# A change to a kernel

A Trainium2 kernel in Tile for eight cores. Each change is traced through the code before it is run; then its result is given, and at the end why.

## The reference

~~~python
import numpy as np
import jax
import jax.numpy as jnp
def _softmax(x, axis=-1):
    return jax.nn.softmax(x, axis=axis)
def _gelu(x):
    return jax.nn.gelu(x, approximate=True)
def _silu(x):
    return jax.nn.silu(x)
def _sigmoid(x):
    return jax.nn.sigmoid(x)
def _layernorm(x, axis=-1, eps=1e-05):
    m = jnp.mean(x, axis=axis, keepdims=True)
    v = jnp.var(x, axis=axis, keepdims=True)
    return (x - m) / jnp.sqrt(v + eps)
def _scatter_add(tgt, idx, src, axis=0):
    return tgt.at[idx].add(src)
def _segment_sum(src, seg, n):
    return jax.ops.segment_sum(src, seg, n)
kernel_name = 'mk_macaron_d1_jaxref_r4_5ff95c'
def setup_float32(seed: int=0):
    np.random.seed(seed)
    _w = jnp.asarray
    def _L0_attn_setup():
        import jax, jax.numpy as jnp
        import numpy as np
        CHUNK = 32
        key = jax.random.key(0)
        ks = jax.random.split(key, 7)
        B, T, D = (4, 2048, 256)
        s = 1.0 / np.sqrt(D)
        return {'x': jax.random.normal(ks[0], (B, T, D), jnp.float32), 'W_q': jax.random.normal(ks[1], (D, D), jnp.float32) * s, 'W_k': jax.random.normal(ks[2], (D, D), jnp.float32) * s, 'W_v': jax.random.normal(ks[3], (D, D), jnp.float32) * s, 'W_g': jax.random.normal(ks[4], (D, D), jnp.float32) * s, 'W_o': jax.random.normal(ks[5], (D, D), jnp.float32) * s, 'log_decay': jax.random.normal(ks[6], (D,), jnp.float32) * 0.1}
    _L0_attn_in = _L0_attn_setup()
    def _L0_ffn_setup():
        import jax, jax.numpy as jnp
        import numpy as np
        B, N, D = (4, 1024, 256)
        E, S, F = (16, 64, 512)
        DO = 256
        EPS = 1e-05
        def _layernorm(x, g, b):
            mu = jnp.mean(x, axis=-1, keepdims=True)
            var = jnp.mean(jnp.square(x - mu), axis=-1, keepdims=True)
            return (x - mu) * jax.lax.rsqrt(var + EPS) * g + b
        key = jax.random.key(0)
        ks = jax.random.split(key, 8)
        d = {'x': jax.random.normal(ks[0], (B, N, D), dtype=jnp.float32), 'norm_g': jnp.ones((D,), jnp.float32), 'norm_b': jnp.zeros((D,), jnp.float32), 'slot_g': jnp.ones((D,), jnp.float32), 'slot_b': jnp.zeros((D,), jnp.float32), 'scale': jnp.ones((1,), jnp.float32), 'slot_embeds': jax.random.normal(ks[1], (E, S, D), jnp.float32) / np.sqrt(D), 'Wg': jax.random.normal(ks[2], (E, D, F), jnp.float32) * np.sqrt(2.0 / (D + F)), 'bg': jnp.zeros((E, F), jnp.float32), 'Wu': jax.random.normal(ks[3], (E, D, F), jnp.float32) * np.sqrt(2.0 / (D + F)), 'bu': jnp.zeros((E, F), jnp.float32), 'Wd': jax.random.normal(ks[4], (E, F, DO), jnp.float32) * np.sqrt(2.0 / (F + DO)), 'bd': jnp.zeros((E, DO), jnp.float32)}
        return d
    _L0_ffn_in = _L0_ffn_setup()
    _d = {'L0_attn_x': _L0_attn_in['x'], 'L0_attn_W_q': _L0_attn_in['W_q'], 'L0_attn_W_k': _L0_attn_in['W_k'], 'L0_attn_W_v': _L0_attn_in['W_v'], 'L0_attn_W_g': _L0_attn_in['W_g'], 'L0_attn_W_o': _L0_attn_in['W_o'], 'L0_attn_log_decay': _L0_attn_in['log_decay'], 'L0_ffn_norm_g': _L0_ffn_in['norm_g'], 'L0_ffn_norm_b': _L0_ffn_in['norm_b'], 'L0_ffn_slot_g': _L0_ffn_in['slot_g'], 'L0_ffn_slot_b': _L0_ffn_in['slot_b'], 'L0_ffn_scale': _L0_ffn_in['scale'], 'L0_ffn_slot_embeds': _L0_ffn_in['slot_embeds'], 'L0_ffn_Wg': _L0_ffn_in['Wg'], 'L0_ffn_bg': _L0_ffn_in['bg'], 'L0_ffn_Wu': _L0_ffn_in['Wu'], 'L0_ffn_bu': _L0_ffn_in['bu'], 'L0_ffn_Wd': _L0_ffn_in['Wd'], 'L0_ffn_bd': _L0_ffn_in['bd']}
    _x0 = _d['L0_attn_x']
    _d['L0_attn_x'] = jax.random.normal(jax.random.fold_in(jax.random.key(0), 1), (4, 2048, 256), dtype=_x0.dtype)
    del _x0
    return _d
def reference_float32(L0_attn_x, L0_attn_W_q, L0_attn_W_k, L0_attn_W_v, L0_attn_W_g, L0_attn_W_o, L0_attn_log_decay, L0_ffn_norm_g, L0_ffn_norm_b, L0_ffn_slot_g, L0_ffn_slot_b, L0_ffn_scale, L0_ffn_slot_embeds, L0_ffn_Wg, L0_ffn_bg, L0_ffn_Wu, L0_ffn_bu, L0_ffn_Wd, L0_ffn_bd):
    def _L0_attn_ref(x, W_q, W_k, W_v, W_g, W_o, log_decay):
        import jax, jax.numpy as jnp
        import numpy as np
        CHUNK = 32
        B, T, D = x.shape
        C = CHUNK
        nc = T // C
        Q = x @ W_q.T
        K = x @ W_k.T
        V = x @ W_v.T
        decay = jax.lax.stop_gradient(jax.nn.sigmoid(log_decay[0]))
        pos = jnp.arange(C, dtype=x.dtype)
        diff = pos[:, None] - pos[None, :]
        mask = jnp.where(diff >= 0, decay ** diff, jnp.zeros((), x.dtype))
        Qc = Q.reshape(B, nc, C, D)
        Kc = K.reshape(B, nc, C, D)
        Vc = V.reshape(B, nc, C, D)
        S = jnp.einsum('bncd,bnkd->bnck', Qc, Kc) * mask
        O = jnp.einsum('bnck,bnkd->bncd', S, Vc).reshape(B, T, D)
        gate = jax.nn.sigmoid(x @ W_g.T)
        out = gate * O @ W_o.T + x
        return out
    def _L0_ffn_ref(x, norm_g, norm_b, slot_g, slot_b, scale, slot_embeds, Wg, bg, Wu, bu, Wd, bd):
        import jax, jax.numpy as jnp
        import numpy as np
        B, N, D = (4, 1024, 256)
        E, S, F = (16, 64, 512)
        DO = 256
        EPS = 1e-05
        def _layernorm(x, g, b):
            mu = jnp.mean(x, axis=-1, keepdims=True)
            var = jnp.mean(jnp.square(x - mu), axis=-1, keepdims=True)
            return (x - mu) * jax.lax.rsqrt(var + EPS) * g + b
        x = _layernorm(x, norm_g, norm_b)
        se = _layernorm(slot_embeds, slot_g, slot_b) * scale
        logits = jnp.einsum('bnd,esd->bnes', x, se)
        dispatch = jax.nn.softmax(logits, axis=1)
        combine = jax.nn.softmax(logits.reshape(x.shape[0], x.shape[1], -1), axis=-1)
        slots = jnp.einsum('bnd,bnes->besd', x, dispatch)
        gate = jax.nn.gelu(jnp.einsum('besd,edf->besf', slots, Wg) + bg[None, :, None, :], approximate=False)
        up = jnp.einsum('besd,edf->besf', slots, Wu) + bu[None, :, None, :]
        eout = jnp.einsum('besf,efo->beso', gate * up, Wd) + bd[None, :, None, :]
        eout = eout.reshape(eout.shape[0], -1, eout.shape[-1])
        return jnp.einsum('bns,bso->bno', combine, eout)
    x = L0_attn_x
    x = x + 0.5 * _L0_ffn_ref(_layernorm(x, axis=-1), L0_ffn_norm_g, L0_ffn_norm_b, L0_ffn_slot_g, L0_ffn_slot_b, L0_ffn_scale, L0_ffn_slot_embeds, L0_ffn_Wg, L0_ffn_bg, L0_ffn_Wu, L0_ffn_bu, L0_ffn_Wd, L0_ffn_bd)
    x = x + _L0_attn_ref(_layernorm(x, axis=-1), L0_attn_W_q, L0_attn_W_k, L0_attn_W_v, L0_attn_W_g, L0_attn_W_o, L0_attn_log_decay)
    x = x + 0.5 * _L0_ffn_ref(_layernorm(x, axis=-1), L0_ffn_norm_g, L0_ffn_norm_b, L0_ffn_slot_g, L0_ffn_slot_b, L0_ffn_scale, L0_ffn_slot_embeds, L0_ffn_Wg, L0_ffn_bg, L0_ffn_Wu, L0_ffn_bu, L0_ffn_Wd, L0_ffn_bd)
    return x
_drawn_inputs = setup_float32
def setup_float32(seed=0):
    import zlib
    import numpy as np
    out = dict(_drawn_inputs(seed))
    spreads = {'L0_ffn_norm_g': (1.0, 0.2),
     'L0_ffn_norm_b': (0.0, 0.1),
     'L0_ffn_slot_g': (1.0, 0.2),
     'L0_ffn_slot_b': (0.0, 0.1),
     'L0_ffn_bg': (0.0, 0.1),
     'L0_ffn_bu': (0.0, 0.1),
     'L0_ffn_bd': (0.0, 0.1)}
    factors = {}
    for name, (base, spread) in spreads.items():
        noise = np.random.default_rng([zlib.crc32(name.encode()), seed]).standard_normal(out[name].shape)
        drawn = base * np.exp(spread * noise) if base else spread * noise
        out[name] = jnp.asarray(drawn.astype(out[name].dtype))
    for name, factor in factors.items():
        out[name] = (out[name] * factor).astype(out[name].dtype)
    return out
def setup_inputs():
    return {k: jnp.asarray(v).astype(jnp.bfloat16) for k, v in setup_float32(0).items()}
def reference(**inputs):
    out = reference_float32(**{k: v.astype(jnp.float32) for k, v in inputs.items()})
    return jax.tree.map(lambda v: v.astype(jnp.bfloat16), out)
~~~

## The kernel

This version passes the check below.

~~~python
import concourse.bass as bass
import numpy as np
from contextlib import contextmanager
import concourse.tile as tile
from concourse import mybir
from concourse.libnrt import get_dma_mask_from_physical, logical_to_physical_core_id
from concourse.libnrt import PhysicalAddress
ACT = mybir.ActivationFunctionType
OP = mybir.AluOpType
AX = mybir.AxisListType
F32 = mybir.dt.float32
BF = mybir.dt.bfloat16
ENG = mybir.EngineType
D = 256
NT = 8
EPS = 1e-5
HOP = 0.16
NCH = 8
def input_shard_spec():
    ab = ("core_a", "core_b")
    return {
        "L0_attn_x": (ab, "hbm", None),
        "L0_ffn_Wg": ("hbm", None, None),
        "L0_ffn_Wu": ("hbm", None, None),
        "L0_ffn_Wd": ("hbm", None, None),
        "L0_ffn_bg": ("hbm", None),
        "L0_ffn_bu": ("hbm", None),
        "L0_ffn_bd": ("hbm", None),
    }
def _peer(arm, rank):
    base = arm.logical - arm.logical % 8
    phys = logical_to_physical_core_id(base + rank, arm.node_id_4)
    pa = PhysicalAddress.from_phys(phys)
    mask = get_dma_mask_from_physical(arm.pa.phys, phys)
    return dict(pid=pa.pnc, routing_id=pa.rid, dma_engine_mask=mask)
class _Op:
    __slots__ = ("eng", "fn", "dur", "lat", "deps", "idx", "start", "end", "prio", "succ")
def _is_ap(v):
    return hasattr(v, "tensor") and hasattr(v, "ap") and hasattr(v, "offset")
def _bytes(ap):
    if "dram" in str(ap.space).lower():
        return None
    dims = list(ap.ap)
    sz = mybir.dt.size(ap.dtype)
    p0 = ap.start_partition()
    np_ = dims[0][1]
    pstep = dims[0][0]
    off = ap.offset % pstep if pstep else ap.offset
    idx = np.zeros(1, dtype=np.int64)
    for st, n in dims[1:]:
        idx = (idx[:, None] + st * np.arange(n)[None, :]).reshape(-1)
    idx = np.unique(idx + off) * sz // 2
    if sz == 4:
        idx = np.concatenate([idx, idx + 1])
    return ap.tensor.name, p0 // 32, (p0 + np_ - 1) // 32, idx
class _Eng:
    def __init__(self, rec, name, real):
        self._r, self._n, self._e = rec, name, real
    def __getattr__(self, m):
        real = getattr(self._e, m)
        def call(*a, **k):
            self._r.record(self._n, m, real, a, k)
        return call
class _Rec:
    def __init__(self, tc):
        nc = tc.nc
        self.tc = tc
        self.ops = []
        self.last = {}
        self._grp = None
        self.V = _Eng(self, "DVE", nc.vector)
        self.S = _Eng(self, "ACT", nc.scalar)
        self.P = _Eng(self, "POOL", nc.gpsimd)
        self.T = _Eng(self, "PE", nc.tensor)
        self.Y = _Eng(self, "SP", nc.sync)
    def _state(self, name):
        if name not in self.last:
            self.last[name] = ({}, {})
        return self.last[name]
    def _touch(self, op, ap, write):
        b = _bytes(ap)
        if b is None:
            return
        name, q0, q1, idx = b
        wr, rd = self._state(name)
        for q in range(q0, q1 + 1):
            for g in set((idx // 2).tolist()):
                key = (q, g)
                if key in wr:
                    op.deps.add(wr[key])
                if write:
                    for r in rd.get(key, ()):
                        op.deps.add(r)
                    wr[key] = op.idx
                    rd[key] = []
                else:
                    rd.setdefault(key, []).append(op.idx)
    def op(self, eng, fn, reads=(), writes=(), dur=0.1, lat=0.0):
        o = _Op()
        o.eng, o.fn, o.dur, o.lat = eng, fn, dur, lat
        o.deps, o.idx, o.succ = set(), len(self.ops), []
        self.ops.append(o)
        for r in reads:
            self._touch(o, r, False)
        for w in writes:
            self._touch(o, w, True)
        o.deps.discard(o.idx)
        return o
    def record(self, eng, m, real, a, k):
        outs, reads = [], []
        if "out" in k:
            outs.append(k["out"])
            rest = list(a)
        else:
            outs.append(a[0])
            rest = list(a[1:])
        for kk, v in k.items():
            if kk == "out":
                continue
            if kk == "accum_out":
                outs.append(v)
            else:
                rest.append(v)
        reads = [r for r in rest if _is_ap(r)]
        n = outs[0].free_size()
        lat = 0.0
        if m == "dma_start":
            dur, lat = 0.57, 2.2 + outs[0].nbytes() / 330e3
        elif eng == "PE":
            dur = max(n, 48) / 1950.0 + 0.003
            lat = 0.06
        elif eng == "ACT":
            dur = (n + (61 if "psum" in str(reads[0].space).lower() else 112)) / 1200.0
            if "accum_out" in k:
                dur += 0.093
        elif eng == "DVE":
            i0 = reads[0] if reads else outs[0]
            if m in ("bn_stats", "tensor_tensor_reduce", "tensor_reduce"):
                n = max(n, i0.free_size())
            ps = any("psum" in str(x.space).lower() for x in reads[:2] + outs[:1])
            bf = all(mybir.dt.size(x.dtype) == 2 for x in reads[:1] + outs[:1])
            f = 1.0
            if bf and not ps:
                f = 0.5 if m.startswith("tensor_tensor") and m == "tensor_tensor" else 1.0
                if m in ("tensor_copy", "tensor_scalar"):
                    f = 0.25
            dur = (64 + n * f) / 960.0 + (0.06 if "accum_out" in k else 0.0)
            if any(_is_ap(v) for kk, v in k.items() if kk == "scalar") or \
                    any(_is_ap(v) for v in a[2:4] if m in ("tensor_scalar",)):
                dur += 0.05
            lat = 0.05
        else:
            if m == "tensor_tensor":
                dur = 0.09 + n * 2.1 / 1000.0
                if k.get("op") == OP.pow:
                    dur = 0.3 + 0.19 * n
            elif m in ("tensor_scalar",):
                dur = 0.1 + n * 1.2 / 1000.0
            else:
                dur = 0.1 + n / 1000.0
        if self._grp is not None and eng == "PE":
            self._grp.append((lambda: real(*a, **k), reads, outs, dur, lat))
            return
        self.op(eng, lambda: real(*a, **k), reads, outs, dur, lat)
    @contextmanager
    def group(self):
        self._grp = []
        yield
        g, self._grp = self._grp, None
        def go():
            for c in g:
                c[0]()
        self.op("PE", go, [r for c in g for r in c[1]], [w for c in g for w in c[2]],
                sum(c[3] for c in g), g[-1][4])
    def schedule(self):
        ops = self.ops
        for o in ops:
            for d in o.deps:
                ops[d].succ.append(o.idx)
        for o in reversed(ops):
            best = 0.0
            for s in o.succ:
                t = ops[s]
                hop = 0.0 if (t.eng == o.eng and o.eng == "PE") else HOP
                best = max(best, hop + o.lat + t.prio)
            o.prio = o.dur + best
        free = {}
        left = [len(o.deps) for o in ops]
        avail = {}
        ready = {}
        for o in ops:
            if not left[o.idx]:
                ready.setdefault(o.eng, []).append((0.0, o.idx))
        done = 0
        order = []
        dma = 0.0
        while done < len(ops):
            best = None
            for e, lst in ready.items():
                if not lst:
                    continue
                f = free.get(e, 0.0)
                t = max(f, min(r for r, _ in lst))
                if best is None or t < best[0]:
                    best = (t, e)
            t, e = best
            lst = ready[e]
            cand = [(-ops[i].prio, i, r) for r, i in lst if r <= t + 1e-9]
            _, i, r = min(cand)
            lst.remove((r, i))
            o = ops[i]
            o.start, o.end = t, t + o.dur
            free[e] = o.end
            order.append(i)
            done += 1
            for s in o.succ:
                q = ops[s]
                hop = 0.0 if (q.eng == o.eng and o.eng == "PE") else HOP + o.lat
                avail[s] = max(avail.get(s, 0.0), o.end + hop)
                left[s] -= 1
                if not left[s]:
                    ready.setdefault(q.eng, []).append((avail[s], s))
        self.est = max(o.end for o in ops)
        return order
    def run(self):
        order = self.schedule()
        E = ENG
        with self.tc.manual_schedule(engines={E.PE, E.Activation, E.DVE, E.Pool, E.SP}):
            for i in order:
                self.ops[i].fn()
def kernel(tc, ins, outs):
    with tc.sbuf_pool(name="const", bufs=1) as cp, \
         tc.psum_pool(name="ps", bufs=1) as pp:
        _body(tc, ins, outs, cp, pp)
def _body(tc, ins, outs, cp, pp):
    nc = tc.nc
    ins = {k: v[:] for k, v in ins.items()}
    out = outs[0][:]
    slsend = [cp.tile([128, 4, 130], mybir.dt.int32, name="slsend")] * 2
    slrecv = [cp.tile([128, 4, 130], mybir.dt.int32, name=f"slrecv{k}") for k in range(2)]
    eown = [cp.tile([128, 4, 256], BF, name="eown")] * 2
    erecv = [cp.tile([128, 4, 256], BF, name=f"erecv{k}") for k in range(2)]
    orecv = cp.tile([128, NCH, 7, NT // NCH, 256], BF, name="orecv")
    osend = cp.tile([128, NT, D], BF, name="sb")
    wTh = [cp.tile([128, 516], mybir.dt.int32, name=f"wTh{k}") for k in range(2)]
    with tc.collective(
        replica_groups=[list(range(8))],
        shared_outs=[t[:] for t in slrecv + erecv] + [orecv[:], wTh[0][:]],
        sems=7 + NCH,
    ) as cc:
        R = _Rec(tc)
        _main(tc, nc, R, ins, out, cp, pp, cc, list(cc.sems),
              slsend, slrecv, eown, erecv, orecv, osend, wTh)
        R.run()
def _main(tc, nc, R, ins, out, cp, pp, cc, sems, slsend, slrecv, eown, erecv, orecv, osend, wTh):
    V, S, P, T, Y = R.V, R.S, R.P, R.T, R.Y
    rots = {}
    def rot(name, shape, dt, n):
        if name not in rots:
            rots[name] = [[cp.tile(shape, dt, name=f"{name}{k}") for k in range(n)], 0]
        r = rots[name]
        r[1] += 1
        return r[0][(r[1] - 1) % n]
    def const(name, shape, dt):
        return cp.tile(shape, dt, name=name)
    ps = pp.tile([128, 8, 512], F32, name="ps")
    def bank(b, lo=0, hi=512):
        return ps[:, b, lo:hi]
    def bank2(b):
        return ps[:, b:b + 2, :].rearrange("p b c -> p (b c)")
    def bankh(b, lo=0, hi=1024):
        return ps[:, b, :].bitcast(BF)[:, lo:hi]
    qn = {}
    def quarter(b):
        q = qn.get(b, 0)
        qn[b] = q + 1
        return bankh(b, (q % 4) * 256, (q % 4) * 256 + 256)
    def swap(dst, src, sem):
        box = {}
        def send():
            for arm in tc.SwitchCoreId([ENG.Pool], n=128):
                rank = arm.logical % 8
                to = _peer(arm, rank ^ 1)
                cc.remote_dma(dst, src, remote_sem=sem, **to)
                box["inc"] = bin(to["dma_engine_mask"]).count("1")
        def wait():
            cc.wait_inc(sem, box["inc"], acquire=[dst])
        s = R.op("POOL", send, [src], [], 1.2, 2.5)
        w = R.op("POOL", wait, [src], [dst], 0.05)
        w.deps.add(s.idx)
    xb = const("xb", [128, NT, D], BF)
    xv = ins["L0_attn_x"].flatten_outer_dims().rearrange("(i p) d -> p i d", p=128)
    for lo, hi in ((0, 2), (2, 5), (5, 8)):
        Y.dma_start(xb[:, lo:hi, :], xv[:, lo:hi, :])
    rows = const("rows", [128, 4, D], BF)
    for k, nm in enumerate(["slot_g", "slot_b", "norm_g", "norm_b"]):
        S.dma_start(rows[:, k, :], ins["L0_ffn_" + nm].unsqueeze(0).broadcast_to([128, D]))
    scl = const("scl", [128, 1], BF)
    S.dma_start(scl[:], ins["L0_ffn_scale"].unsqueeze(0).broadcast_to([128, 1]))
    sb = osend
    sev = ins["L0_ffn_slot_embeds"].flatten_outer_dims()
    def load_se():
        pid = nc.sync.partition_id()
        own = nc.sync.snap((pid % 2) * 512)
        nc.sync.dma_start(sb[:, 0:4, :],
                          sev[bass.ds(own, 512), :].rearrange("(i p) d -> p i d", p=128))
    R.op("SP", load_se, [], [sb[:, 0:4]], 2.0, 2.5)
    ldt = const("ldt", [128, 1], BF)
    Y.dma_start(ldt[:], ins["L0_attn_log_decay"][0:1].unsqueeze(0).broadcast_to([128, 1]))
    gbr = const("gbr", [4, 128], BF)
    for q, nm in enumerate(["norm_g", "norm_b"]):
        Y.dma_start(gbr[2 * q:2 * q + 2, :], ins["L0_ffn_" + nm].rearrange("(k p) -> k p", p=128))
    bdt = const("bdt", [128, 4, D], BF)
    bdv = ins["L0_ffn_bd"].rearrange("(j e) d -> e j d", e=2)
    for e in range(2):
        Y.dma_start(bdt[64 * e:64 * e + 64], bdv[e:e + 1].broadcast_to([64, 4, D]))
    bgu = const("bgu", [128, 2, 4, 128], BF)
    P.memset(bgu[:], 0.0)
    wat = {}
    for nm in ["W_q", "W_k", "W_v", "W_g", "W_o"]:
        wat[nm] = const("n" + nm, [128, 2, D], BF)
        Y.dma_start(wat[nm][:], ins["L0_attn_" + nm].rearrange("(k p) d -> p k d", p=128))
    for q, nm in enumerate(["bg", "bu"]):
        Y.dma_start(bgu[0:8, q], ins["L0_ffn_" + nm].rearrange("(j e) (f p) -> (e f) j p", e=2, p=128))
    wg = const("wg", [128, 8, 2, 512], BF)
    wu = const("wu", [128, 8, 2, 512], BF)
    wd = const("wd", [128, 4, 4, 2, 256], BF)
    wgv = ins["L0_ffn_Wg"].rearrange("e (k p) f -> p e k f", p=128)
    wuv = ins["L0_ffn_Wu"].rearrange("e (k p) f -> p e k f", p=128)
    for e in range(8):
        Y.dma_start(wg[:, e], wgv[:, e])
        Y.dma_start(wu[:, e], wuv[:, e])
        Y.dma_start(wd[:, e // 2, :, e % 2, :],
                    ins["L0_ffn_Wd"][e].rearrange("(f p) o -> p f o", p=128))
    ident = const("ident", [128, 128], BF)
    def mk_ident():
        g = nc.gpsimd
        g.memset(ident[:], 1.0)
        g.affine_select(out=ident[:], in_=ident[:], compare_op=OP.is_equal, fill=0.0, base=0,
                        pattern=[[-1, 128]], channel_multiplier=1)
    R.op("POOL", mk_ident, [], [ident[:]], 0.5)
    mhalf = const("mhalf", [128, NT], F32)
    P.memset(mhalf[:], -0.5)
    xh = const("xh", [128, NT, 258], BF)
    P.memset(xh[:, :, 128:129], 1.0)
    P.memset(xh[:, :, 257:258], 0.0)
    sel = const("sel", [128, 512], BF)
    def mk_sel():
        g = nc.gpsimd
        g.memset(sel[:], 1.0)
        g.affine_select(out=sel[:], in_=sel[:], compare_op=OP.is_ge, fill=0.0, base=0,
                        pattern=[[1, 512]], channel_multiplier=-64)
        g.affine_select(out=sel[:], in_=sel[:], compare_op=OP.is_ge, fill=0.0, base=63,
                        pattern=[[-1, 512]], channel_multiplier=64)
    R.op("POOL", mk_sel, [], [sel[:]], 2.0)
    def stats(srcs, a, b):
        k = len(srcs)
        st = rot("bn", [128, 4, 6], F32, 4)
        mv = rot("mv", [128, 4, 2], F32, 8)
        r = rot("r", [128, 4], F32, 8)
        t = rot("rst", [128, 4], F32, 4)
        for q, s_ in enumerate(srcs):
            V.bn_stats(st[:, q, :], s_)
            V.bn_aggr(mv[:, q, :], st[:, q, :])
        P.tensor_scalar(t[:, 0:k], mv[:, 0:k, 1], a, b, op0=OP.mult, op1=OP.add)
        P.tensor_tensor(r[:, 0:k], t[:, 0:k], mhalf[:, 0:k], op=OP.pow)
        return mv, r
    sclf = const("sclf", [128, 1], F32)
    V.tensor_copy(sclf[:], scl[:])
    GN = const("GN", [128, D], F32)
    GB = const("GB", [128, D], F32)
    BN = const("BN", [128, 258], F32)
    tb = rot("u", [128, D], F32, 2)
    sg = const("sg", [128, 4], F32)
    Dm = [const(f"Dm{k}", [128, NT, 512], BF) for k in range(2)]
    P.memset(BN[:, 128:129], 0.0)
    V.scalar_tensor_tensor(GN[:], in0=rows[:, 0, :], scalar=sclf[:], in1=rows[:, 2, :],
                           op0=OP.mult, op1=OP.mult)
    V.scalar_tensor_tensor(GB[:], in0=rows[:, 0, :], scalar=sclf[:], in1=rows[:, 3, :],
                           op0=OP.mult, op1=OP.mult)
    V.tensor_reduce(sg[:, 0:1], GB[:], axis=AX.X, op=OP.add)
    V.tensor_scalar(sg[:, 1:2], sg[:, 0:1], -1.0, None, op0=OP.mult)
    V.scalar_tensor_tensor(tb[:], in0=rows[:, 1, :], scalar=sclf[:], in1=rows[:, 3, :],
                           op0=OP.mult, op1=OP.mult)
    V.tensor_reduce(sg[:, 2:3], tb[:], axis=AX.X, op=OP.add)
    V.scalar_tensor_tensor(tb[:], in0=rows[:, 1, :], scalar=sclf[:], in1=rows[:, 2, :],
                           op0=OP.mult, op1=OP.mult)
    V.tensor_scalar(BN[:, 0:128], tb[:, 0:128], tb[:, 255:256], None, op0=OP.subtract)
    V.tensor_scalar(BN[:, 129:257], tb[:, 128:256], tb[:, 255:256], None, op0=OP.subtract)
    wv = [w[:, 0:512].bitcast(BF).rearrange("p (k s) -> p k s", k=2) for w in wTh]
    cv = [w[:, 512:516].bitcast(F32) for w in wTh]
    wD = const("wD", [128, 2, 512], BF)
    jk = const("jk", [128, D], BF)
    def se_group(lo, n, mv, r):
        u = Dm[0][:, lo:lo + n, :].bitcast(F32)
        t = Dm[1][:].rearrange("p a b -> p (a b)")[:, lo * 516:(lo + n) * 516].bitcast(F32) \
            .rearrange("p (a b) -> p a b", b=258)
        sm = rot("sm", [128, 4, 4], F32, 2)
        for q in range(n):
            V.scalar_tensor_tensor(u[:, q, :], in0=sb[:, lo + q, :], scalar=mv[:, q, 0:1], in1=GN[:],
                                   op0=OP.subtract, op1=OP.mult)
        V.scalar_tensor_tensor(sm[:, 1, 0:n], in0=u[:, :, 255], scalar=-1.0, in1=r[:, 0:n],
                               op0=OP.mult, op1=OP.mult)
        for q in range(n):
            S.activation(t[:, q, :].rearrange("p (a b) -> p a b", b=129)[:, :, 0:128],
                         u[:, q, :].rearrange("p (a b) -> p a b", b=128), ACT.Identity,
                         scale=r[:, q:q + 1], bias=sm[:, 1, q:q + 1])
        for q in range(n):
            V.tensor_tensor_reduce(out=jk[:], in0=sb[:, lo + q, :], in1=GB[:], scale=1.0, scalar=0.0,
                                   op0=OP.mult, op1=OP.add, accum_out=sm[:, 0, q:q + 1])
        V.scalar_tensor_tensor(sm[:, 2, 0:n], in0=mv[:, 0:n, 0], scalar=sg[:, 1:2], in1=sm[:, 0, 0:n],
                               op0=OP.mult, op1=OP.add)
        V.tensor_tensor(sm[:, 3, 0:n], sm[:, 2, 0:n], r[:, 0:n], op=OP.mult)
        V.tensor_scalar(cv[1][:, lo:lo + n], sm[:, 3, 0:n], sg[:, 2:3], None, op0=OP.add)
        V.tensor_scalar(t[:, :, 128], sm[:, 3, 0:n], sg[:, 2:3], None, op0=OP.add)
        for q in range(n):
            i = lo + q
            wl = rot("wl", [128, D], BF, 2)
            P.tensor_tensor(wl[:], t[:, q, 0:256], BN[:, 0:256], op=OP.add)
            pt = quarter(7)
            for k in range(2):
                T.transpose(pt[:, k * 128:(k + 1) * 128], wl[:, k * 128:(k + 1) * 128], ident[:])
            S.copy(wv[1][:, :, i * 128:(i + 1) * 128], pt.rearrange("p (k s) -> p k s", k=2))
    x1 = const("x1", [128, NT, D], F32)
    xT = const("xT", [128, NT, 2, 128], BF)
    CT = const("CT", [128, NT, 8, 128], BF)
    negm = const("negm", [128, NT], F32)
    csum = const("csum", [128, NT], F32)
    crec = const("crec", [128, NT], F32)
    run = const("run", [128, 1024], BF)
    def ffn_in(i, src, mv, r, q, pt, lb, ct_copy):
        P.tensor_scalar(
            xh[:, i, :].rearrange("p (a b) -> p a b", b=129)[:, :, 0:128],
            src.rearrange("p (a b) -> p a b", b=128),
            mv[:, q, 0:1], r[:, q:q + 1], op0=OP.subtract, op1=OP.mult)
        for k in range(2):
            T.transpose(pt[:, k * 128:(k + 1) * 128], xh[:, i, k * 128:(k + 1) * 128], ident[:])
        S.copy(xT[:, i].rearrange("p k s -> p (k s)"), pt)
        L = bank2(lb)
        for h in range(2):
            with R.group():
                for k in range(2):
                    T.matmul(L[:, h * 512:(h + 1) * 512], lhsT=xT[:, i, k, :],
                             rhs=wv[h][:, k, :], start=(k == 0), stop=(k == 1))
        lc = run if i == 0 else rot("lc", [128, 1024], BF, 2)
        V.tensor_scalar(lc[:], L, -1.0, None, op0=OP.mult, op1=OP.min,
                        accum_out=negm[:, i:i + 1])
        C = rot("C", [128, 1024], BF, 3)
        S.activation(C[:], L, ACT.Exp, bias=negm[:, i:i + 1], accum_out=csum[:, i:i + 1])
        if i:
            V.tensor_tensor(run[:], run[:], lc[:], op=OP.min)
        dst = CT[:, i].rearrange("p t n -> p (t n)")
        for ct, lo, n, copies in ct_copy:
            for st in range(lo, lo + n):
                T.transpose(ct[:, (st - lo) * 128:(st - lo + 1) * 128],
                            C[:, st * 128:(st + 1) * 128], ident[:])
            for eng, a, b in copies:
                eng(dst[:, a:b], ct[:, a - lo * 128:b - lo * 128])
    def ffn_mid(f):
        rr = rot("rr", [128, NT], F32, 2)
        rB = rot("rB", [128, NT], BF, 2)
        rS = rot("rS", [128, NT], F32, 2)
        for h in range(2):
            pt = bankh(4, h * 512, h * 512 + 512)
            hs = slice(4 * h, 4 * h + 4)
            for q in range(4):
                st = 4 * h + q
                T.transpose(pt[:, q * 128:(q + 1) * 128], run[:, st * 128:(st + 1) * 128], ident[:])
            V.tensor_reduce(rS[:, hs], pt.rearrange("p (t n) -> p t n", t=4), axis=AX.X, op=OP.min)
            V.tensor_tensor(rB[:, hs], rS[:, hs], cv[h], op=OP.add)
            for q in range(4):
                T.matmul(ps[0:1, 5, q * 128:(q + 1) * 128] if h == 0 else ps[0:1, 6, q * 128:(q + 1) * 128],
                         lhsT=rB[:, 4 * h + q:4 * h + q + 1], rhs=ident[:], start=True, stop=True)
            (V.tensor_copy if h == 0 else S.copy)(wD[0:1, h, :], ps[0:1, 5 + h, :])
        V.tensor_copy(rr[:], rB[:])
        nd = 0
        for h in range(2):
            for g in range(4):
                L = bank2((0, 2, 6)[nd % 3])
                nd += 1
                for q in range(2):
                    i = 2 * g + q
                    with R.group():
                        T.matmul(L[:, q * 512:(q + 1) * 512], lhsT=xT[:, i, 0, :],
                                 rhs=wv[h][:, 0, :], start=True, stop=False)
                        T.matmul(L[:, q * 512:(q + 1) * 512], lhsT=xT[:, i, 1, :],
                                 rhs=wD[:, h, :], start=False, stop=True)
                S.activation(Dm[h][:, 2 * g:2 * g + 2, :].rearrange("p q s -> p (q s)"), L, ACT.Exp)
            if h == 0:
                for j in range(4):
                    acc = bank(4 + j % 2)
                    with R.group():
                        for i in range(NT):
                            T.matmul(acc[:, 0:257], lhsT=Dm[0][:, i, j * 128:(j + 1) * 128],
                                     rhs=xh[:, i, 0:257], start=(i == 0), stop=(i == NT - 1))
                    V.tensor_copy(slsend[f][:, j, 0:128].bitcast(BF).rearrange("p (a b) -> p a b", b=128),
                                  acc[:, 0:258].rearrange("p (a b) -> p a b", b=129)[:, :, 0:128])
                    sc = slsend[f][:, j, 128:130].bitcast(F32)
                    V.tensor_copy(sc[:, 0:1], acc[:, 128:129])
                    V.tensor_copy(sc[:, 1:2], rr[:, j:j + 1])
                swap(slrecv[f][:], slsend[f][:], sems[f])
        rv = slrecv[f][:, :, 128:130].bitcast(F32)
        mn = rot("mn", [128, 4], F32, 2)
        V.tensor_tensor(mn[:], rr[:, 4:8], rv[:, :, 1], op=OP.min)
        ee = rot("ee", [128, 2, 4], F32, 2)
        V.tensor_tensor(ee[:, 0], mn[:], rr[:, 4:8], op=OP.subtract)
        V.tensor_tensor(ee[:, 1], mn[:], rv[:, :, 1], op=OP.subtract)
        S.activation(ee[:], ee[:], ACT.Exp)
        s1 = rot("s1", [128, 4], F32, 2)
        V.tensor_tensor(s1[:], ee[:, 1], rv[:, :, 0], op=OP.mult)
        for j in range(4):
            acc = bank(4 + j)
            with R.group():
                for i in range(NT):
                    T.matmul(acc[:, 0:257], lhsT=Dm[1][:, i, j * 128:(j + 1) * 128],
                             rhs=xh[:, i, 0:257], start=(i == 0), stop=(i == NT - 1))
            den = rot("den", [128, 4], F32, 4)
            V.scalar_tensor_tensor(den[:, 0:1], in0=acc[:, 128:129], scalar=ee[:, 0, j:j + 1],
                                   in1=s1[:, j:j + 1], op0=OP.mult, op1=OP.add)
            V.reciprocal(den[:, 1:2], den[:, 0:1])
            V.tensor_tensor(den[:, 2:4], den[:, 1:2].broadcast_to([128, 2]), ee[:, :, j], op=OP.mult)
            t1 = rot("u", [128, D], F32, 2)
            S.activation(t1[:], slrecv[f][:, j, 0:128].bitcast(BF), ACT.Copy, scale=den[:, 3:4])
            sl = rot("sl", [128, D], BF, 2)
            V.scalar_tensor_tensor(
                sl[:].rearrange("p (a b) -> p a b", b=128),
                in0=acc[:, 0:258].rearrange("p (a b) -> p a b", b=129)[:, :, 0:128],
                scalar=den[:, 2:3], in1=t1[:].rearrange("p (a b) -> p a b", b=128),
                op0=OP.mult, op1=OP.add)
            pt = quarter(3)
            for k in range(2):
                T.transpose(pt[:, k * 128:(k + 1) * 128], sl[:, k * 128:(k + 1) * 128], ident[:])
            sT = rot("sT", [128, 2, 128], BF, 2)
            V.tensor_scalar(sT[:, 0, :], pt[:, 0:128], gbf[:, 0:1], gbf[:, 2:3],
                            op0=OP.mult, op1=OP.add)
            S.activation(sT[:, 1, :], pt[:, 128:256], ACT.Identity, scale=gbf[:, 1:2], bias=gbf[:, 3:4])
            b0 = 0 if j % 2 == 0 else 4
            for g, w_ in ((0, wg), (1, wu)):
                dst = bank(b0 + g)
                with R.group():
                    T.matmul(dst, lhsT=bgu[:, g, j, :], rhs=sel[:], start=True, stop=False)
                    for e in range(2):
                        for ft in range(4):
                            c0 = e * 256 + ft * 64
                            for k in range(2):
                                T.matmul(dst[:, c0:c0 + 64],
                                         lhsT=w_[:, 2 * j + e, k, ft * 128:(ft + 1) * 128],
                                         rhs=sT[:, k, e * 64:(e + 1) * 64],
                                         start=False, stop=(e == 1 and ft == 3 and k == 1))
            gl = rot("gl", [128, 512], BF, 2)
            S.activation(gl[:], bank(b0), ACT.Gelu)
            hh = rot("hh", [128, 4, 2, 64], BF, 2)
            V.tensor_tensor(hh[:].rearrange("p f e s -> p e f s"),
                            bank(b0 + 1).rearrange("p (e f s) -> p e f s", e=2, f=4),
                            gl[:].rearrange("p (e f s) -> p e f s", e=2, f=4), op=OP.mult)
            dn = bank(2)
            with R.group():
                for ft in range(4):
                    T.matmul(dn, lhsT=hh[:, ft].rearrange("p e s -> p (e s)"),
                             rhs=wd[:, j, ft].rearrange("p e o -> p (e o)"),
                             start=(ft == 0), stop=(ft == 3))
            for e in range(2):
                pr = slice(64 * e, 64 * e + 64)
                V.tensor_tensor(eown[f][pr, j, :], ps[pr, 2, e * 256:(e + 1) * 256],
                                bdt[pr, j, :], op=OP.add)
            if j == 2:
                swap(erecv[f][:, 0:3], eown[f][:, 0:3], sems[2 + f])
            if j == 3:
                swap(erecv[f][:, 3:4], eown[f][:, 3:4], sems[4 + f])
        V.reciprocal(crec[:], csum[:])
        V.tensor_scalar(crec[:], crec[:], 0.5, None, op0=OP.mult)
    def combine(f, i, b, split):
        acc = bank(b, 0, 256)
        def part(sts):
            with R.group():
                for st in sts:
                    src = eown[f] if st >= 4 else erecv[f]
                    T.matmul(acc, lhsT=CT[:, i, st, :], rhs=src[:, st % 4, :],
                             start=(st == 4), stop=(st == 3))
        if split:
            part((4, 5, 6))
            part((7,))
            part((0, 1, 2))
            part((3,))
        else:
            part((4, 5, 6, 7, 0, 1, 2, 3))
        return acc
    xs = []
    for g in range(4):
        xs.append(stats([xb[:, 2 * g + q, :] for q in range(2)], 1.0 + EPS, EPS * EPS))
    for g in range(2):
        mv, r = stats([sb[:, 2 * g + q, :] for q in range(2)], 1.0, EPS)
        se_group(2 * g, 2, mv, r)
    swap(wTh[0][:], wTh[1][:], sems[6])
    for h in range(2):
        P.tensor_copy(wD[:, h, :], wv[h][:, 1, :])
    for i in range(NT):
        mv, r = xs[i // 2]
        ffn_in(i, xb[:, i, :], mv, r, i % 2, quarter(4), 2 * (i % 2),
               [(bankh(5 + i % 2), 0, 8, [(S.copy, 0, 768), (V.tensor_copy, 768, 1024)])])
    gbf = const("gbf", [128, 4], F32)
    pt = quarter(7)
    T.transpose(pt[:, 0:4], gbr[:], ident[0:4, 0:4])
    V.tensor_copy(gbf[:], pt[:, 0:4])
    Am = const("Am", [128, 2, D], BF)
    for it in range(2):
        pa = bank(7, it * 256, it * 256 + 256)
        with R.group():
            for o in range(2):
                T.matmul(pa, lhsT=wat["W_q"][:, o, it * 128:(it + 1) * 128],
                         rhs=wat["W_k"][:, o, :], start=(o == 0), stop=(o == 1))
        S.copy(Am[:, it, :], pa)
    wTt = {}
    for n_, nm in enumerate(["W_v", "W_g", "W_o"]):
        wTt[nm] = const("t" + nm, [128, 2, D], BF)
        pt = bankh(7, (n_ % 2) * 512, (n_ % 2) * 512 + 512)
        for it in range(2):
            for o in range(2):
                T.transpose(pt[:, it * 256 + o * 128:it * 256 + (o + 1) * 128],
                            wat[nm][:, o, it * 128:(it + 1) * 128], ident[:])
        S.copy(wTt[nm][:].rearrange("p k d -> p (k d)"), pt)
    mask = const("mask", [128, 4, 32], F32)
    dif = const("dif", [128, 32], F32)
    dec = const("dec", [128, 1], F32)
    dps = const("dps", [128, 32], F32)
    pw = const("pw", [128, 32], F32)
    P.memset(mask[:], 0.0)
    def mk_dif():
        for b in range(4):
            nc.gpsimd.iota(dif[32 * b:32 * b + 32, :], pattern=[[1, 32]], base=0,
                           channel_multiplier=-1, allow_small_or_imprecise_dtypes=True)
    R.op("POOL", mk_dif, [], [dif[:]], 0.6)
    S.activation(dec[:], ldt[:], ACT.Tanh, scale=0.5)
    V.tensor_scalar(dec[:], dec[:], 0.5, 0.5, op0=OP.mult, op1=OP.add)
    V.tensor_scalar(dps[:], dif[:], 0.0, None, op0=OP.max)
    V.tensor_scalar(dif[:], dif[:], 0.0, 0.5, op0=OP.is_ge, op1=OP.mult)
    P.tensor_tensor(pw[:], dec[:].broadcast_to([128, 32]), dps[:], op=OP.pow)
    P.tensor_tensor(pw[:], pw[:], dif[:], op=OP.mult)
    for b in range(4):
        P.tensor_copy(mask[32 * b:32 * b + 32, b, :], pw[32 * b:32 * b + 32, :])
    ffn_mid(0)
    def attn_tile(i):
        acc = combine(0, i, (4, 0, 1, 2, 3, 4, 4, 4)[i], i < 5)
        V.scalar_tensor_tensor(x1[:, i, :], in0=acc, scalar=crec[:, i:i + 1],
                               in1=xb[:, i, :], op0=OP.mult, op1=OP.add)
        mv, r = stats([x1[:, i, :]], 1.0, EPS)
        y = rot("y", [128, D], BF, 3)
        P.tensor_scalar(y[:], x1[:, i, :], mv[:, 0, 0:1], r[:, 0:1],
                        op0=OP.subtract, op1=OP.mult)
        P.tensor_tensor(x1[:, i, :], x1[:, i, :], y[:], op=OP.add)
        pt = bankh(6, 768, 1024)
        for k in range(2):
            T.transpose(pt[:, k * 128:(k + 1) * 128], y[:, k * 128:(k + 1) * 128], ident[:])
        yT = rot("yT", [128, 2, 128], BF, 3)
        S.copy(yT[:].rearrange("p k s -> p (k s)"), pt)
        pq = bank(5)
        for w_, o0 in ((Am, 0), (wTt["W_g"], 256)):
            for jt in range(2):
                with R.group():
                    for k in range(2):
                        T.matmul(pq[:, o0 + jt * 128:o0 + (jt + 1) * 128],
                                 lhsT=w_[:, k, jt * 128:(jt + 1) * 128], rhs=yT[:, k, :],
                                 start=(k == 0), stop=(k == 1))
        qT = rot("qT", [128, 2, 128], BF, 3)
        S.copy(qT[:].rearrange("p k s -> p (k s)"), pq[:, 0:256])
        th = rot("th", [128, 256], F32, 2)
        S.activation(th[:], pq[:, 256:512], ACT.Tanh, scale=0.5)
        pv = bank(6)
        with R.group():
            for k in range(2):
                T.matmul(pv[:, 0:256], lhsT=yT[:, k, :], rhs=wTt["W_v"][:, k, :],
                         start=(k == 0), stop=(k == 1))
        with R.group():
            for k in range(2):
                T.matmul(pv[:, 256:384], lhsT=yT[:, k, :], rhs=qT[:, k, :],
                         start=(k == 0), stop=(k == 1))
        vb = rot("vb", [128, D], BF, 3)
        S.copy(vb[:], pv[:, 0:256])
        sT = rot("sTa", [128, 128], BF, 3)
        V.tensor_tensor(sT[:], pv[:, 256:384], mask[:].rearrange("p a b -> p (a b)"), op=OP.mult)
        po = bank(7)
        for k in range(2):
            T.matmul(po[:, k * 128:(k + 1) * 128], lhsT=vb[:, k * 128:(k + 1) * 128],
                     rhs=sT[:], start=True, stop=True)
        go = rot("go", [128, 2, 128], BF, 3)
        V.scalar_tensor_tensor(go[:].rearrange("p k s -> p (k s)"), in0=th[:], scalar=1.0,
                               in1=po[:, 0:256], op0=OP.add, op1=OP.mult)
        with R.group():
            for k in range(2):
                T.matmul(po[:, 256:512], lhsT=go[:, k, :], rhs=wTt["W_o"][:, k, :],
                         start=(k == 0), stop=(k == 1))
        V.tensor_tensor(x1[:, i, :], x1[:, i, :], po[:, 256:512], op=OP.add)
        mv2, r2 = stats([x1[:, i, :]], 1.0 + EPS, EPS * EPS)
        ffn_in(i, x1[:, i, :], mv2, r2, 0, bankh(6, 768, 1024), 2 * (i % 2),
               [(bankh(4, 512, 1024), 4 * h, 4, [(S.copy, 512 * h, 512 * h + 512)]) for h in range(2)])
    for i in range(NT):
        attn_tile(i)
    ffn_mid(1)
    TPC = NT // NCH
    ov = out.flatten_outer_dims().rearrange("(r i p) d -> p r i d", r=8, i=NT, p=128)
    def gather(c):
        lo, hi = c * TPC, (c + 1) * TPC
        pl, ph = lo - LAG * TPC, hi - LAG * TPC
        def go():
            for arm in tc.SwitchCoreId([ENG.Pool, ENG.SP], n=128):
                rank = arm.logical % 8
                if rank == 0:
                    tot = 0
                    for r in range(1, 8):
                        src = logical_to_physical_core_id(arm.logical + r, arm.node_id_4)
                        tot += bin(get_dma_mask_from_physical(src, arm.pa.phys)).count("1")
                    if lo < NT:
                        nc.sync.dma_start(ov[:, 0, lo:hi], osend[:, lo:hi])
                    if pl >= 0:
                        cc.wait_inc(sems[7 + c - LAG], tot, acquire=[orecv[:, c - LAG]])
                        for i in range(pl, ph):
                            nc.sync.dma_start(ov[:, 1:8, i], orecv[:, c - LAG, :, i - pl])
                elif lo < NT:
                    cc.remote_dma(orecv[:, c, rank - 1], osend[:, lo:hi],
                                  remote_sem=sems[7 + c], **_peer(arm, 0))
        R.op("POOL", go, [osend[:, lo:hi]] if lo < NT else [osend[:, NT - 1:NT]], [order[:]], 0.8)
    order = const("order", [128, 1], F32)
    LAG = 2
    for i in range(NT):
        acc = combine(1, i, (0, 1, 6, 7, 3, 4, 5, 2)[i], True)
        V.scalar_tensor_tensor(osend[:, i, :], in0=acc, scalar=crec[:, i:i + 1],
                               in1=x1[:, i, :], op0=OP.mult, op1=OP.add)
        if i % TPC == TPC - 1:
            gather(i // TPC)
    for c in range(NCH, NCH + LAG):
        gather(c)
~~~

## The check

Each version is built for the chip and then run in the instruction-level simulator with its race detector on. The run must end, and the outputs must be finite and agree with the reference within bounds. A version can fail by a data race, a semaphore race, a deadlock, NaN or inf, wrong values, a read of memory that it has not written, or a refusal by the build. The simulator fills memory that was never written with NaN and refuses most reads of bytes that still belong to an earlier tile. Tile gives a tile its slot at its first write; tiles of one tag take their slots in the order in which the code first writes them, while other ready work may be reordered; a deadlock over slots is found when the kernel is built.

## Change 1, to the kernel above

~~~diff
--- before.py
+++ after.py
@@ -429,7 +429,7 @@
     crec = const("crec", [128, NT], F32)
     run = const("run", [128, 1024], BF)
     def ffn_in(i, src, mv, r, q, pt, lb, ct_copy):
-        P.tensor_scalar(
+        V.tensor_scalar(
             xh[:, i, :].rearrange("p (a b) -> p a b", b=129)[:, :, 0:128],
             src.rearrange("p (a b) -> p a b", b=128),
             mv[:, q, 0:1], r[:, q:q + 1], op0=OP.subtract, op1=OP.mult)
@@ -639,16 +639,19 @@
     for b in range(4):
         P.tensor_copy(mask[32 * b:32 * b + 32, b, :], pw[32 * b:32 * b + 32, :])
     ffn_mid(0)
-    def attn_tile(i):
-        acc = combine(0, i, (4, 0, 1, 2, 3, 4, 4, 4)[i], i < 5)
+    def first(i, b, split):
+        acc = combine(0, i, b, split)
         V.scalar_tensor_tensor(x1[:, i, :], in0=acc, scalar=crec[:, i:i + 1],
                                in1=xb[:, i, :], op0=OP.mult, op1=OP.add)
+    def attn_tile(i):
+        if i >= 5:
+            first(i, 4, False)
         mv, r = stats([x1[:, i, :]], 1.0, EPS)
         y = rot("y", [128, D], BF, 3)
-        P.tensor_scalar(y[:], x1[:, i, :], mv[:, 0, 0:1], r[:, 0:1],
+        V.tensor_scalar(y[:], x1[:, i, :], mv[:, 0, 0:1], r[:, 0:1],
                         op0=OP.subtract, op1=OP.mult)
         P.tensor_tensor(x1[:, i, :], x1[:, i, :], y[:], op=OP.add)
-        pt = bankh(6, 768, 1024)
+        pt = bankh(6, 512, 768)
         for k in range(2):
             T.transpose(pt[:, k * 128:(k + 1) * 128], y[:, k * 128:(k + 1) * 128], ident[:])
         yT = rot("yT", [128, 2, 128], BF, 3)
@@ -666,19 +669,19 @@
         th = rot("th", [128, 256], F32, 2)
         S.activation(th[:], pq[:, 256:512], ACT.Tanh, scale=0.5)
         pv = bank(6)
+        po = bank(7)
         with R.group():
             for k in range(2):
                 T.matmul(pv[:, 0:256], lhsT=yT[:, k, :], rhs=wTt["W_v"][:, k, :],
                          start=(k == 0), stop=(k == 1))
         with R.group():
             for k in range(2):
-                T.matmul(pv[:, 256:384], lhsT=yT[:, k, :], rhs=qT[:, k, :],
+                T.matmul(po[:, 0:128], lhsT=yT[:, k, :], rhs=qT[:, k, :],
                          start=(k == 0), stop=(k == 1))
         vb = rot("vb", [128, D], BF, 3)
         S.copy(vb[:], pv[:, 0:256])
         sT = rot("sTa", [128, 128], BF, 3)
-        V.tensor_tensor(sT[:], pv[:, 256:384], mask[:].rearrange("p a b -> p (a b)"), op=OP.mult)
-        po = bank(7)
+        V.tensor_tensor(sT[:], po[:, 0:128], mask[:].rearrange("p a b -> p (a b)"), op=OP.mult)
         for k in range(2):
             T.matmul(po[:, k * 128:(k + 1) * 128], lhsT=vb[:, k * 128:(k + 1) * 128],
                      rhs=sT[:], start=True, stop=True)
@@ -693,6 +696,8 @@
         mv2, r2 = stats([x1[:, i, :]], 1.0 + EPS, EPS * EPS)
         ffn_in(i, x1[:, i, :], mv2, r2, 0, bankh(6, 768, 1024), 2 * (i % 2),
                [(bankh(4, 512, 1024), 4 * h, 4, [(S.copy, 512 * h, 512 * h + 512)]) for h in range(2)])
+    for i in range(5):
+        first(i, (4, 0, 1, 2, 3)[i], True)
     for i in range(NT):
         attn_tile(i)
     ffn_mid(1)
~~~

### Trace

1. The hunks in order.
   - `ffn_in`: the write of `xh[:, i]` moves from `P.tensor_scalar` to `V.tensor_scalar`.
   - New `first(i, b, split)`: holds `combine(0, ...)` and the first write of `x1[:, i]`. `attn_tile` calls it only for i = 5, 6, 7, with bank 4, unsplit.
   - `y`: moves from Pool to DVE. Its transpose output moves to `bankh(6, 512, 768)`.
   - The score product moves from `pv[:, 256:384]` (bank 6) to `po[:, 0:128]` (bank 7), and `sT` reads it there.
   - The combines of tiles 0..4 are recorded before any attention tile, in banks 4, 0, 1, 2, 3, split.

2. DVE operands. In `xh` and `y` the scalars `mv[...]` and `r[...]` are both F32 `[128, 1]`. The Trainium skill's page "DVE: scalar operands, raw-bit mode, write accounting and state across instructions" requires two pointer scalars to share a dtype, and they do. The inputs are `xb` (BF) or `x1` (F32) in SBUF, and the outputs are BF in SBUF. The second half of an `xh` row starts at element 129, an odd multiple of 2 bytes, which is element-aligned. `record` collects all APs among the positional arguments, so `mv` and `r` enter `reads` on DVE as they did on Pool. The operands are legal and tracked.

3. Does anything write `x1`, `crec` or `CT` too soon for the moved `first`? `crec` is written at the end of `ffn_mid(0)`, before the new loop. For tile 0, `first(0, 4, True)` reads `CT[:, 0]`, and the new `CT[:, 0]` comes from `ffn_in` inside `attn_tile(0)`, recorded later. `_touch` adds the write-after-read edge. Tile 4 behaves the same way. For tile 7, `first(7, 4, False)` is the first call in `attn_tile(7)`, so old `CT[:, 7]` is read before it is replaced. `stats([x1[:, i, :]])` follows the write for each i: 0..4 from the loop, 5..7 from the call. All eight rows are covered once.

4. Bank 6, in fp32 columns. `pv[:, 0:256]` is 0..255, `bankh(6, 512, 768)` is 256..383, and `bankh(6, 768, 1024)` is 384..511. They are disjoint. A bf16 transpose clears the bank's written-bits, as the skill's "PSUM — Partial Sum Buffer" page states. Could one land between k=0 and k=1 of the V product? That pair is inside one `R.group()`, recorded as one op whose `go` emits both matmuls consecutively. The PE performs matmuls in program order, so nothing intervenes. Each transpose has 128 contiguous bf16 columns from an even start, so every pair is an aligned word.

5. Bank 7, tile 0. The score group writes columns 0..127 with `start` at k=0, and `sT` reads them on DVE. Then `po` k=0 overwrites 0..127 and k=1 writes 128..255, each start and stop. The overwrite needs `sT`, and also has an address edge after its read. `go` reads 0..255, and the W_o group writes 256..511. Tile 1's score group writes 0..127 after `go` of tile 0 has read it. It may precede tile 0's DVE read of 256..511, but its start clears bits and leaves that data. The tile 7 case is identical. Simultaneous same-bank access by PE and DVE is ordered by the framework's bank tracking, since `ps` is one tensor.

6. Split combines are four separate ops: `part((4,5,6))`, `part((7,))`, `part((0,1,2))`, `part((3,))`. Could a PE op in the same bank with other columns clear the bits between them? Edges are by 4-byte word, so each bank needs a check.
   - Bank 4 (tile 0): the j=3 gate group fills the bank and precedes part one by address. The CT transposes at 256..511 need tile 0's `x1`, hence the finished combine.
   - Bank 0 (tile 1) and bank 1 (tile 2): the last earlier users are the full-bank gate and up groups of j=2. Tile 0's L halves write all 512 columns of each, so they wait for the DVE reads of columns 0..255.
   - Bank 2 (tile 3): the j=3 `dn` fills the bank and precedes part one. The e=1 read of columns 256..511 may come later, but `start` does not change that data. Tile 1's L waits.

7. Bank 3 (tile 4) is different. `quarter(3)` gives j=0..3 the fp32 ranges 0..127, 128..255, 256..383 and 384..511. The combine covers 0..255, so it has address edges only to j=0 and j=1. Part one reads `eown[:, 0:3]`, which depends on the j=2 transpose. The j=3 transpose at 384..511 has no edge to part one. If it were issued after part one, on a chip it would clear the bits and `part((7,))` would overwrite three terms. Formerly tile 4's combine was recorded after tile 1's and tile 3's L in banks 2 and 3, which excluded this.

8. Can `schedule` choose that order? The j=3 transpose needs `sl` of j=3, from `acc = bank(7)`, `Dm[1]` and the received slots. None of these waits for j=2's gate work. Its `sl` slot is j=1's, free after j=1's transpose. Its priority includes about 2.4 µs of j=3 gate and up matmuls, then Gelu, `hh`, `dn` and `eown`, above that of j=2's later steps. Part one instead waits for j=2's roughly 2.4 µs of matmuls, Gelu, `hh`, `dn` and both bias adds. During that tail the PE already has j=3's gate work, which requires the transpose. So the transpose is estimated well ahead. The emitted PE order is static, so runtime timing cannot alter it. `combine(1, 4, 3, True)` has the same geometry, with the same relation of `quarter(3)` to its first part. This is a schedule argument, not an edge, and a residual risk remains.

9. Tiles 5, 6, 7 in bank 4: `first` is one group on columns 0..255, while CT transposes use 256..511. An atomic group cannot have its bits cleared midway, and transposes accumulate nothing.

10. Waiting. Dependencies always point to a lower index, so the record has no cycle. Swap waits and their semaphores 0..6 are untouched, and all cores derive the same order. The moved ops remove Pool work without removing a wait. Rotating buffers `y`, `yT`, `qT`, `vb`, `sTa`, `th` and `go` keep their counts and their address edges. No new tile is allocated.

11. The forecast is a pass. The riskiest new access is tile 4's split accumulation in bank 3 beside the j=3 slot transpose. It is held by the priority order around `pt = quarter(3)` and by part one's need for `eown` of j=2. The other banks are closed by full-width overlaps or by data dependence.

Verdict before the run: it passes the check (chance of passing: 82 in 100).

### Result

The version passed the check.

## Why change 1 passed

A near version gave wrong values:

~~~text
AssertionError: relative error 1.176389e+00 > 2e-2
assert 1.1763893487230421 < 0.02
~~~

From that version to this one:

~~~diff
--- before.py
+++ after.py
@@ -640,8 +640,11 @@
         P.tensor_copy(mask[32 * b:32 * b + 32, b, :], pw[32 * b:32 * b + 32, :])
     ffn_mid(0)
-    def attn_tile(i):
-        acc = accs[i] if i in accs else combine(0, i, 4, False)
+    def first(i, b, split):
+        acc = combine(0, i, b, split)
         V.scalar_tensor_tensor(x1[:, i, :], in0=acc, scalar=crec[:, i:i + 1],
                                in1=xb[:, i, :], op0=OP.mult, op1=OP.add)
+    def attn_tile(i):
+        if i >= 5:
+            first(i, 4, False)
         mv, r = stats([x1[:, i, :]], 1.0, EPS)
         y = rot("y", [128, D], BF, 3)
@@ -649,5 +652,5 @@
                         op0=OP.subtract, op1=OP.mult)
         P.tensor_tensor(x1[:, i, :], x1[:, i, :], y[:], op=OP.add)
-        pt = bankh(6, 768, 1024)
+        pt = bankh(6, 512, 768)
         for k in range(2):
             T.transpose(pt[:, k * 128:(k + 1) * 128], y[:, k * 128:(k + 1) * 128], ident[:])
@@ -667,4 +670,5 @@
         S.activation(th[:], pq[:, 256:512], ACT.Tanh, scale=0.5)
         pv = bank(6)
+        po = bank(7)
         with R.group():
             for k in range(2):
@@ -673,11 +677,10 @@
         with R.group():
             for k in range(2):
-                T.matmul(pv[:, 256:384], lhsT=yT[:, k, :], rhs=qT[:, k, :],
+                T.matmul(po[:, 0:128], lhsT=yT[:, k, :], rhs=qT[:, k, :],
                          start=(k == 0), stop=(k == 1))
         vb = rot("vb", [128, D], BF, 3)
         S.copy(vb[:], pv[:, 0:256])
         sT = rot("sTa", [128, 128], BF, 3)
-        V.tensor_tensor(sT[:], pv[:, 256:384], mask[:].rearrange("p a b -> p (a b)"), op=OP.mult)
-        po = bank(7)
+        V.tensor_tensor(sT[:], po[:, 0:128], mask[:].rearrange("p a b -> p (a b)"), op=OP.mult)
         for k in range(2):
             T.matmul(po[:, k * 128:(k + 1) * 128], lhsT=vb[:, k * 128:(k + 1) * 128],
@@ -694,5 +697,6 @@
         ffn_in(i, x1[:, i, :], mv2, r2, 0, bankh(6, 768, 1024), 2 * (i % 2),
                [(bankh(4, 512, 1024), 4 * h, 4, [(S.copy, 512 * h, 512 * h + 512)]) for h in range(2)])
-    accs = {i: combine(0, i, (4, 0, 1, 2, 3)[i], True) for i in range(5)}
+    for i in range(5):
+        first(i, (4, 0, 1, 2, 3)[i], True)
     for i in range(NT):
         attn_tile(i)
~~~

The easiest place to break was the early combines of tiles 0..4. They leave sums in banks 4, 0, 1, 2, 3, and `ffn_in` overwrites the columns of those sums in four of those banks: tile 0's `L = bank2(lb)` fills banks 0 and 1, tile 1's fills 2 and 3. The rule comes from the code: `_touch` orders accesses as recorded, so a read recorded after an overwrite is made to wait for it and gets the new data.

In this version `first` records `V.scalar_tensor_tensor(x1[:, i, :], in0=acc, ...)` right after each combine. Tile 0's L then carries write-after-read edges to the reads of tiles 1 and 2, and tile 1's L to those of tiles 3 and 4.

The near version recorded only combines in `accs = {i: combine(0, i, (4, 0, 1, 2, 3)[i], True) for i in range(5)}` and left the reads to `attn_tile`. Tile 1's read of bank 0 and tile 2's of bank 1 followed tile 0's L; that of tile 3, in bank 2, followed tile 1's L, and that of tile 4, in bank 3, followed tile 3's L. Logits were read in place of combine sums, ordered and finite, which fits relative error 1.176389 with no race. The message names no tile, but these lines make four tiles wrong on every schedule.

The passing kernel was protected because each tile's combine and read stood together inside `attn_tile`.

On a chip. No chip run of this version is shown, and a pass in the simulator leaves that open.

The trace in hindsight. Step 6 decided it, with "Tile 0's L halves write all 512 columns of each, so they wait for the DVE reads of columns 0..255"; step 3 adds that the x1 writes of tiles 0..4 come from the loop. The last step nevertheless ranked bank 3 as the riskier place.

Step 8 is false in "about 2.4 µs of j=3 gate and up matmuls", and again in "roughly 2.4 µs" for j=2. By `record`, one group is a 512-column matmul, 0.266 µs, plus 16 of 64 columns, 0.573 µs: 0.84 µs, so about 1.68 µs of PE time for gate and up. The priority of the j=3 transpose includes only one of the two groups, because `schedule` takes the longest chain and neither group depends on the other. The argument survives the smaller numbers.

Its order for the j=3 transpose in bank 3 was an estimate; the correct outputs show no harm in the emitted order, but add no edge.

To carry over. When PSUM accumulations are hoisted ahead of a loop under a recorder that orders accesses as recorded, check that each bank's read is recorded before the next write of that bank in the loop, and check the written-bits of partly covered banks separately.
